# A change to a kernel

A Trainium2 kernel in raw Bass. Each change is traced through the code before it is run; then its result is given, and at the end why.

## The inputs

From the reference program:

~~~python
kernel_name = 'mk_adaln_d1_jaxref_r8_6d5e88'
~~~

The reference program's inputs, by name, type and shape:

~~~text
L0_attn_x: float32 [32, 256, 128]
L0_attn_Wq1: float32 [128, 128]
L0_attn_bq1: float32 [128]
L0_attn_Wk1: float32 [128, 128]
L0_attn_bk1: float32 [128]
L0_attn_Wk2: float32 [128, 128]
L0_attn_bk2: float32 [128]
L0_attn_Wproj: float32 [128, 128]
L0_attn_bproj: float32 [128]
L0_ffn_centroids: float32 [8, 128]
L0_ffn_ln_g: float32 [8, 128]
L0_ffn_ln_b: float32 [8, 128]
L0_ffn_W1: float32 [8, 128, 512]
L0_ffn_b1: float32 [8, 512]
L0_ffn_W2: float32 [8, 512, 128]
L0_ffn_b2: float32 [8, 128]
L0_c: float32 [32, 128]
L0_wmod: float32 [128, 768]
~~~

## The kernel

This version passes the check below. Parts that the changes do not touch are left out, as marked.

~~~python
import math
from contextlib import ExitStack
import numpy as np
import concourse.bass as bass
from concourse import mybir
P = 128
F32 = mybir.dt.float32
BF16 = mybir.dt.bfloat16
I32 = mybir.dt.int32
ALU = mybir.AluOpType
ACT = mybir.ActivationFunctionType
AX = mybir.AxisListType
LN_EPS = 1e-5
CUM_EPS = 1e-6
MA_SLOPE = 0.02
MA_K = 0.02
LN_SCALE = 2.0 ** -44
LN_SHIFT = -44 * 0.6931471805599453
def build_block(nc, x, Wq1, bq1, Wk1, bk1, Wk2, bk2, Wproj, bproj, centroids, ln_g, ln_b,
                W1, b1, W2, b2, cond, wmod, out):
    B, L, D = x.shape
    E, _, F = W1.shape
    T = B * L
    NT = T // P
    CS = 2
    CT = CS * L
    CN = CT // P
    NC = T // CT
    GT = 2 * CN
    NG = NT // GT
    FT = 2 * P
    FS = FT // P
    FC = F // P
    RS = T + FT
    W = D + 1
    RW = W + 2 * D
    NV = 2 + FC
    XR = 8
    RR = 8
    UR = 12
    FR = 9
    IR = 16
    WR = 3
    G1 = 5
    N1 = G1 * GT * P // FT - E + 1
    NF = T // FT - E + 1
    N2 = NF - N1
    NB = (T - NF * FT) // P + E - 1
    NJ = NF + (NB + 1) // 2
    NE = NF + NB
    ISQ = float(D) ** -0.5
    KAPPA = MA_SLOPE * ISQ
    STEPS = NC + 6
# ... lines 54 to 56 left out
    rows_dram = nc.dram_tensor("expert_rows", (E * RS + FT, RW), F32, kind="Internal").ap()
    gates_dram = nc.dram_tensor("gates_rows", (2, B, D), F32, kind="Internal").ap()
    shift_dram = nc.dram_tensor("shift_rows", (3, B, D), BF16, kind="Internal").ap()
    with ExitStack() as ctx:
        def sb(name, shape, dt=F32):
            return ctx.enter_context(nc.sbuf_tensor(name, shape, dt))
        def sem(name):
            return ctx.enter_context(nc.semaphore(name))
# ... lines 65 to 67 left out
        bank = [ctx.enter_context(nc.psum_tensor(f"bank{i}", [P, 512], F32)) for i in range(8)]
        ps_t, ps_q, ps_k, ps_k2, ps_proj, ps_h, ps_gate, ps_rank = bank
        ident = sb("ident", [P, P])
        lower = sb("lower", [P, P], BF16)
# ... lines 72 to 120 left out
        def carve(shape):
            a, n = used[0], int(np.prod(shape))
            used[0] += n
            assert used[0] <= 12 * CT
            names = " ".join("abcd"[:len(shape)])
            return shared[:, a:a + n].rearrange(f"p ({names}) -> p {names}", **dict(zip("abcd", shape)))
# ... lines 127 to 129 left out
        SR = carve([CS, L])
# ... lines 131 to 136 left out
        h2T = sb("h2T", [P, 2, CT])
        rows_flat = sb("rows", [P, RR * CN * RW])
        rows = rows_flat[:, :].rearrange("p (k t w) -> p k t w", k=RR, t=CN)
        xbn = sb("xbn", [P, CN, 6])
        zbn = sb("zbn", [P, CN, 6])
        mv = sb("mv", [P, STEPS, 2, CN, 2])
        lnv = sb("lnv", [P, STEPS, 2, CN])
# ... lines 144 to 186 left out
        IN_X = XR * CN * D // (FS * RW)
        full_x = x_flat[:, 0:IN_X * FS * RW].rearrange("p (k s w) -> p k s w", k=IN_X, s=FS)
        full_own = sb("full", [P, FR - IN_X, FS, RW])
        def full(m):
            k = m % FR
            return full_x[:, k, :, :] if k < IN_X else full_own[:, k - IN_X, :, :]
# ... lines 193 to 212 left out
        s_bnx = sem("x_bn"); s_agx = sem("x_aggr"); s_vx = sem("x_var_eps"); s_rx = sem("x_rstd"); s_negm = sem("neg_mean")
        s_bnz = sem("z_bn"); s_agz = sem("z_aggr")
        s_lnv = sem("ln_var"); s_rstd = sem("rstd_ready")
        s_xh = sem("xh_ready"); s_xT = sem("xT_psum"); s_hT = sem("hT_ready")
# ... lines 217 to 221 left out
        s_S2 = sem("S2_ready"); s_M = sem("M_ready")
        s_proj = sem("x1_psum"); s_x1 = sem("x1_ready")
        s_zz = sem("zz_ready"); s_zT = sem("zT_psum"); s_h2T = sem("h2T_ready")
        s_lg = sem("logits_psum"); s_h2 = sem("h2_psum"); s_row = sem("rows_ready")
        s_rt = sem("route_steps"); s_oh = sem("onehot_ready"); s_rank = sem("rank_psum")
        s_sm = sem("slot_products"); s_slot = sem("slots_ready")
        s_tok = sem("token_numbers")
        s_fill = [sem(f"rows_filled{i}") for i in range(RR)]
        s_scat = [sem(f"rows_scattered{i}") for i in range(RR)]
        s_total = sem("totals_psum"); s_plan = sem("plan_steps"); s_planned = sem("plan_ready")
        s_first = sem("first_counts_read"); s_done = sem("first_tiles_of_expert")
# ... lines 233 to 241 left out
        def wait(eng, s, value):
            if value > 0:
                eng.wait_ge(s, value)
        def in_a(c):
            return 0 <= c < NC
        def in_b(j):
            return 0 <= j < NJ
        def scattered(eng, c):
            wait(eng, s_scat[c % RR], 16 * CN * (c // RR))
        def parts(j):
            return range(FS) if j < NF else range(min(FS, NB - FS * (j - NF)))
        def entry(j, t):
            return j if j < NF else NF + FS * (j - NF) + t
        def rows_so_far(j):
            return FS * (j + 1) if j < NJ - 1 else FS * j + len(parts(j))
        def expert_of(eng, j, t=0):
            return eng.value_load(plan[0:1, entry(j, t), 0:1], min_val=0, max_val=E - 1)
        def w1_of(j, t):
            if j < NF:
                return w1_full[:, j % WR, :]
            return w1_block[:, FS * ((j - NF) % WR) + t, :]
        def landed(n, ring):
            return 16 * sum(1 if m < NF else len(parts(m)) for m in range(n % ring, n + 1, ring))
        def hidden_at(j, f):
            if j >= NF and f == FC - 1:
                return ps_h[:, 0:FT]
            return (ps_k2, ps_proj)[f // 2][:, (f % 2) * FT:(f % 2 + 1) * FT]
        def bias_adds(u):
            return 0 if u < 0 else u + 1 if u < NF else NF + sum(len(parts(m)) for m in range(NF, u + 1))
        def rows_loaded(eng, n):
            eng.wait_ge(s_full[n % FR], landed(n, FR))
        def of_expert(table, e, lo, hi):
            return table[:, bass.ds(e, 1), lo:hi].rearrange("p o d -> p (o d)")
        block = ctx.enter_context(nc.Block())
        @block.sync
        def _(sp):
            def load_x(c):
                sp.dma_start(x_in[:, c % XR, :, :], xt[:, c * CN:(c + 1) * CN, :]).then_inc(s_x[c % XR], 16)
            def seqs_of(which, lo, n):
                return (gates_dram[which, lo:lo + n, :].rearrange("s d -> (s d)").partition_broadcast(P)
                        .rearrange("p (s d) -> p s d", s=n))
# ... lines 283 to 308 left out
            def fill(c):
                scattered(sp, c)
                for t in range(L // P):
                    sp.dma_start(rows[:, c % RR, :, W + D:RW].rearrange("p (s t) d -> p s t d", s=CS)[:, :, t, :],
                                 seqs_of(1, c * CS, CS)).then_inc(s_fill[c % RR], 16)
            for c in range(NC + 1):
                if in_a(c):
                    fill(c)
                m = c + 7
                if XR <= m < NC:
                    sp.wait_ge(s_proj, m - XR + 1)
                    load_x(m)
                if c % 2 == 0 and c // 2 < FC:
# ... lines 322 to 335 left out
            sp.wait_ge(s_pad_out, 16 * (E + 1))
            for k in range(RR):
                sp.wait_ge(s_scat[k], 16 * CN * len(range(k, G1 * GT // CN, RR)))
            sp.wait_ge(s_planned, 1)
            for i in range(-3, NJ):
# ... lines 341 to 346 left out
                if in_b(m):
                    if m == N1:
                        for k in range(RR):
                            sp.wait_ge(s_scat[k], 16 * CN * (NC // RR))
                        sp.wait_ge(s_planned, 2)
                    if m == NF:
                        sp.wait_ge(s_planned, 4)
                    if m < IN_X:
                        sp.wait_ge(s_proj, NC - XR + ((m + 1) * FS * RW - 1) // (CN * D) + 1)
                    wait(sp, b_u, m - FR + 1)
                    wait(sp, b_ids, m - FR + 1)
# ... lines 358 to 375 left out
        def _(pool):
# ... lines 377 to 393 left out
            def first_rstd(a):
                pool.wait_ge(s_agx, CN * (a + 1))
                pool.tensor_scalar(veps[:, a, :], mv[:, a, 0, :, 1], LN_EPS, None, ALU.add).then_inc(s_vx, 1)
                pool.wait_ge(s_vx, a + 1)
                pool.tensor_tensor(rstd[:, a, 0, :], veps[:, a, :], neg_half[:, :], ALU.pow).then_inc(s_rx, 1)
                pool.wait_ge(s_rx, a + 1)
            def normalise_x(a):
                if a >= 4:
                    pool.wait_ge(s_rstd, a - 3)
                pool.wait_ge(s_negm, a + 1)
                wait(pool, s_xT, a - 1)
                wait(pool, s_SR, a - 2)
                for t in range(CN):
                    pool.tensor_scalar(xh[:, a % 2, t, :], x_in[:, a % XR, t, :], negm[:, a, 0, t:t + 1],
                                       rstd[:, a, 0, t:t + 1], ALU.add, ALU.mult).then_inc(s_xh, 1)
            def normalise_z(y):
                pool.wait_ge(s_rstd, y + 3)
                pool.wait_ge(s_negm, y + 7)
                wait(pool, s_zT, y - 1)
                for t in range(CN):
                    pool.tensor_scalar(zz[:, y % 2, t, :], rows[:, y % RR, t, W:W + D], negm[:, y + 6, 1, t:t + 1],
                                       rstd[:, y + 6, 1, t:t + 1], ALU.add, ALU.mult).then_inc(s_zz, 1)
            def gate_weights(c):
                if c % 2 == 0:
                    pool.wait_ge(s_ga, 16 * (c // 2 + 1))
                if c == 0:
                    pool.wait_ge(s_wT, 2)
                pool.tensor_tensor(wg[:, CS * c:CS * c + CS, :], wg[:, CS * c:CS * c + CS, :],
                                   wT[:, 3:4, :].to_broadcast([P, CS, D]), ALU.mult).then_inc(s_wg, 1)
            def shift_split():
                pool.wait_ge(s_gate, 2)
                pool.wait_ge(s_params, 16)
                pool.tensor_tensor(shift_f[:, 0, :], gates[:, 0, :], bproj_bc[:, :], ALU.mult).then_inc(s_split, 1)
                for n in range(2):
                    pool.wait_ge(s_split, 1 + 2 * n)
                    pool.tensor_copy(shift_bf[:, n, :], shift_f[:, n, :]).then_inc(s_split, 1)
                    pool.wait_ge(s_split, 2 + 2 * n)
                    pool.tensor_tensor(shift_f[:, n + 1, :], shift_f[:, n, :], shift_bf[:, n, :], ALU.subtract
                                       ).then_inc(s_split, 1)
                pool.wait_ge(s_split, 5)
                pool.tensor_copy(shift_bf[:, 2, :], shift_f[:, 2, :]).then_inc(s_split, 1)
            def number_rows(c):
                scattered(pool, c)
                pool.tensor_copy(rows[:, c % RR, :, D:W].bitcast(I32),
                                 token_no[:, c * CN:(c + 1) * CN].unsqueeze(2)).then_inc(s_tok, 1)
            def scatter(c, tiles):
                if tiles[0] == 0:
                    pool.wait_ge(s_tok, c + 1)
                    pool.wait_ge(s_row, c + 1)
                    pool.wait_ge(s_fill[c % RR], 32 * (c // RR + 1))
                    pool.wait_ge(s_slot, c // 2 + 1)
                for t in tiles:
                    pool.indirect_dma_start(rows_dram, bass.IndirectOffsetOnAxis(
                        ap=slots[:, c * CN + t:c * CN + t + 1], axis=0),
                        rows[:, c % RR, t, :], None).then_inc(s_scat[c % RR], 16)
            for c in range(-3, NC - 1):
                a, y, s = c + 3, c - 2, c - 5
# ... lines 451 to 499 left out
            def take_ids(u):
                rows_loaded(pool, u)
                if u == 0:
                    pool.wait_ge(s_dconst, 13)
                if u == NF:
                    pool.wait_ge(s_planned, 5)
                wait(pool, s_uout[(u - IR) % UR], 16 * FS * ((u - IR) // UR + 1))
                n = len(parts(u))
                pool.tensor_tensor(ids[:, u % IR, 0:n], full(u)[:, 0:n, D:W].bitcast(I32)
                                   .rearrange("p s w -> p (s w)"), twice_i[:, u, 0:n], ALU.add).then_inc(b_ids, 1)
            def store(u):
                k = u % UR
                pool.wait_ge(b_ids, u + 1)
                pool.wait_ge(b_u, u + 1)
                for t in parts(u):
                    pool.indirect_dma_start(out_rows, bass.IndirectOffsetOnAxis(ap=ids[:, u % IR, t:t + 1], axis=0),
                                            u_sb[:, k, t, :], None, bounds_check=T - 1,
                                            oob_is_err=False).then_inc(s_uout[k], 16)
# ... lines 518 to 533 left out
        def _(pe):
            def keep_going(n):
                for _ in range(n):
                    pe.transpose(ps_rank[:, 0:P], ident[:, :], ident[:, :])
# ... lines 538 to 544 left out
            for n, part in enumerate((0, 1, 3, 4)):
                mm = pe.matmul(ps_proj[:, n * B:(n + 1) * B], wmod_sb[:, part * D:(part + 1) * D], condT[:, :],
                               start=True, stop=True)
            mm.then_inc(s_modp, 1)
            keep_going(3)
            pe.wait_ge(s_w, 64)
            for n in range(4):
                mm = pe.transpose(ps_q[:, n * P:(n + 1) * P], w_raw[:, n, :], ident[:, :])
            mm.then_inc(s_wTp, 1)
            def gate_products():
                for n, part in enumerate((2, 5)):
                    mm = pe.matmul(ps_gate[0:B, n * D:(n + 1) * D], condT[:, :], wmod_sb[:, part * D:(part + 1) * D],
                                   start=True, stop=True)
                mm.then_inc(s_gatep, 1)
            def tables():
                pe.wait_ge(s_cent_in, 16)
                pe.transpose(ps_h[:, 0:E], cent_raw[:, :], ident[0:E, 0:E]).then_inc(s_centp, 1)
                pe.wait_ge(s_iota, 3)
                pe.wait_ge(s_const, 6)
                pe.matmul(ps_rank[:, :], ones_bf[0:1, :], base_bf[:, :, :].rearrange("p t e -> p (t e)"),
                          start=True, stop=True, skip_group_check=True)
            def ranks(g):
                pe.wait_ge(s_oh, g + 1)
                wait(pe, s_sm, g)
                if g in (G1, NG - 1):
                    pe.wait_ge(s_first, 1 if g == G1 else 2)
                oh = onehot[:, g % 2, :, :]
                mm = pe.matmul(ps_rank[:, g * GT * E:(g + 1) * GT * E], lower[:, :],
                               oh.rearrange("p t e -> p (t e)"), start=False, stop=True, skip_group_check=True)
                for t in range(GT):
                    first = g * GT + t + 1
                    if first < NT:
                        mm = pe.matmul(ps_rank[:, first * E:].rearrange("p (t e) -> p t e", e=E), ones_bf[:, :],
                                       oh[:, t:t + 1, :].to_broadcast([P, NT - first, E]), start=False, stop=True, skip_group_check=True)
                mm.then_inc(s_rank, 1)
            def transposed(dst, src):
                for t in range(CN):
                    mm = pe.transpose(dst[:, t * P:(t + 1) * P], src(t), ident[:, :])
                return mm
            def turn_z(z):
                pe.wait_ge(s_zz, CN * (z + 1))
                if z < NC - 3:
                    wait(pe, s_hT, 2 * (z + 6) if z + 6 < NC else 2 * NC)
                else:
                    pe.wait_ge(s_Sc, NC)
                    pe.wait_ge(s_h2T, 2 * z)
                transposed(ps_t if z < NC - 3 else ps_k, lambda t: zz[:, z % 2, t, :]).then_inc(s_zT, 1)
            def logits(z):
                pe.wait_ge(s_h2T, 2 * (z + 1))
                if z == 0:
                    pe.wait_ge(s_cent, 1)
                    pe.wait_ge(s_gate, 2)
                wait(pe, s_oh, z // 2)
                if z == 7:
                    pe.wait_ge(s_par, 1)
                for t in range(CN):
                    at = ((z % 2) * CN + t) * E
                    mm = pe.matmul(ps_gate[:, at:at + E], h2T[:, z % 2, t * P:(t + 1) * P], centT[:, :],
                                   start=True, stop=True)
                mm.then_inc(s_lg, 1)
                if z == 6:
                    pe.wait_ge(s_params, 64)
                    for n in range(NV):
                        mm = pe.transpose(ps_gate[:, GT * E + n * E:GT * E + (n + 1) * E],
                                          params[:, n * D:(n + 1) * D], ident[0:E, 0:E])
                    mm.then_inc(s_parp, 1)
            def turn_back(z):
                wait(pe, s_row, z)
                transposed(ps_h, lambda t: h2T[:, z % 2, t * P:(t + 1) * P]).then_inc(s_h2, 1)
            def keys(n):
                pe.wait_ge(s_hT, 2 * (n + 1))
                wait(pe, s_Sc, n)
                if n == 0:
                    pe.wait_ge(s_wT, 2)
                pe.matmul(ps_k[:, :], wT[:, 0, :], hT[:, n % 3, :, :].rearrange("p s l -> p (s l)"),
                          start=True, stop=True).then_inc(s_kp, 1)
            def queries(q):
                if q == 0:
                    keep_going(3)
                wait(pe, s_S2, q)
                pe.matmul(ps_k2[:, :], wT[:, 2, :], hT[:, q % 3, :, :].rearrange("p s l -> p (s l)"),
                          start=True, stop=True).then_inc(s_k2p, 1)
                wait(pe, s_M, q)
                pe.matmul(ps_q[:, :], wT[:, 1, :], hT[:, q % 3, :, :].rearrange("p s l -> p (s l)"),
                          start=True, stop=True).then_inc(s_qp, 1)
            for c in range(-3, NC):
                a, n, q, z = c + 3, c + 2, c + 1, c - 3
                if in_a(z):
                    turn_z(z)
                if in_a(c):
                    wait(pe, s_x1, c)
                    if c == 0:
                        pe.wait_ge(s_mod, 4)
                        pe.wait_ge(s_shift, 16)
                    pe.matmul(ps_proj[:, :], ident[:, :], x_in[:, c % XR, :, :].rearrange("p t d -> p (t d)"),
                              start=True, stop=False)
                    pe.matmul(ps_proj[:, :].rearrange("p (s t d) -> p s t d", s=CS, t=L // P), ones_bf[0:3, :],
                              shift_in[:, CS * c:CS * c + CS, :].unsqueeze(2).to_broadcast([3, CS, L // P, D]),
                              start=False, stop=False)
                    pe.wait_ge(s_Oar, c + 1)
                    pe.wait_ge(s_wg, c + 1)
                    for t in range(CN):
                        s, l = t * P // L, t * P % L
                        pe.matmul(ps_proj[:, t * P:(t + 1) * P], Oar[:, c % 2, s, l:l + P], wg[:, CS * c + s, :],
                                  start=False, stop=False)
                if in_a(z):
                    logits(z)
                    turn_back(z)
                if in_a(n):
                    keys(n)
                if c == -2:
                    queries(0)
                if in_a(q) and q > 0:
                    queries(q)
                if c == NC - 1:
                    turn_z(NC - 3)
                if in_a(c):
                    pe.wait_ge(s_M, c + 1)
                    for t in range(CN):
                        s, l = t * P // L, t * P % L
                        mm = pe.matmul(ps_proj[:, t * P:(t + 1) * P], Mp[:, c % 2, s, l:l + P], wg[:, CS * c + s, :],
                                       start=False, stop=(t == CN - 1))
                    mm.then_inc(s_proj, 1)
                if in_a(a):
                    wait(pe, s_hT, 2 * a)
                    wait(pe, s_h2T, 2 * max(0, z + 1))
                    for t in range(CN):
                        if a == 0 or t == 0:
                            pe.wait_ge(s_xh, CN * a + t + 1 if a == 0 else CN * (a + 1))
                        mm = pe.transpose(ps_t[:, t * P:(t + 1) * P], xh[:, a % 2, t, :], ident[:, :])
                    mm.then_inc(s_xT, 1)
                if c == -3:
                    gate_products()
                    keep_going(5)
                if c == -1:
                    tables()
                g = c - 4
                if g % 2 == 0 and 0 <= g // 2 < NG:
                    ranks(g // 2)
            def hidden(j):
                pe.wait_ge(b_zT, j + 1)
                pe.wait_ge(s_w1[j % WR], landed(j, WR))
                wait(pe, b_hidA, j)
                for f in range(FC):
                    if f == FC - 1:
                        wait(pe, b_hidD, j - NF)
                    if j == 0 and f == 2:
                        pe.wait_ge(s_x1, NC)
                    if j < NF:
                        mm = pe.matmul(hidden_at(j, f), w1_of(j, 0)[:, f * P:(f + 1) * P], zT[:, j % 2, :],
                                       start=True, stop=True)
                    else:
                        for t in parts(j):
                            mm = pe.matmul(hidden_at(j, f)[:, t * P:(t + 1) * P], w1_of(j, t)[:, f * P:(f + 1) * P],
                                           zT[:, j % 2, t * P:(t + 1) * P], start=True, stop=True)
                    mm.then_inc(b_l1, 1)
            def turn_tile(n):
                pe.wait_ge(b_z, rows_so_far(n))
                wait(pe, b_zT, n)
                pe.wait_ge(s_h2T, 2 * (NC - 3))
                for t in parts(n):
                    mm = pe.transpose(ps_t[:, t * P:(t + 1) * P], bz[:, n % 2, t, :], ident[:, :])
                mm.then_inc(b_zTp, 1)
            def expert_out(o):
                k = o % 2
                wait(pe, b_bias, bias_adds(o - 2))
                pe.wait_ge(b_hidA, o + 1)
                wait(pe, b_hidD, o - NF + 1)
                if o < NF:
                    e = expert_of(pe, o)
                for t in parts(o):
                    if o >= NF:
                        e = of_blocks[entry(o, t) - NF]
                    for f in range(FC):
                        mm = pe.matmul((ps_q, ps_k)[k][:, t * D:(t + 1) * D], hid[:, k, f, t * P:(t + 1) * P],
                                       of_expert(w2_all, e, f * D, (f + 1) * D),
                                       start=(f == 0), stop=(f == FC - 1))
                mm.then_inc(b_y, 1)
            of_blocks = []
            pe.wait_ge(s_experts, 16 * FC)
            pe.wait_ge(s_planned, 1)
            turn_tile(0)
            logits(NC - 3)
            turn_back(NC - 3)
            turn_tile(1)
            for j in range(0, NJ + 1):
                if in_b(j):
                    hidden(j)
                if in_b(j + 1) and j > 0:
                    turn_tile(j + 1)
                if j == 0:
                    turn_z(NC - 2)
                    ranks(NG - 2)
                if j in (1, 2):
                    logits(NC - 3 + j)
                    turn_back(NC - 3 + j)
                if j == 1:
                    turn_z(NC - 1)
# ... lines 743 to 759 left out
        def _(act):
# ... lines 761 to 774 left out
            def sum_of(o):
                act.wait_ge(s_proj, o + 1)
                scattered(act, o)
                act.activation(rows[:, o % RR, :, W:W + D], ps_proj[:, :].rearrange("p (t d) -> p t d", t=CN),
                               ACT.Copy).then_inc(s_x1, 1)
            def turned_z(z):
                act.wait_ge(s_zT, z + 1)
                wait(act, s_h2, z - 1)
                src = ps_t if z < NC - 3 else ps_k
                for s in range(CS):
                    act.activation(h2T[:, z % 2, s * L:(s + 1) * L], src[:, s * L:(s + 1) * L], ACT.Identity,
                                   bias=mod[:, 2, z * CS + s:z * CS + s + 1],
                                   scale=mod[:, 3, z * CS + s:z * CS + s + 1]).then_inc(s_h2T, 1)
            def rows_of(z):
                act.wait_ge(s_h2, z + 1)
                act.activation(rows[:, z % RR, :, 0:D], ps_h[:, :].rearrange("p (t d) -> p t d", t=CN),
                               ACT.Copy).then_inc(s_row, 1)
            def minus_means(i, kinds):
                if i == 4:
                    act.wait_ge(s_negm, 4)
                act.activation(negm[:, i, kinds, :], mv[:, i, kinds, :, 0], ACT.Copy, scale=-1.0).then_inc(s_negm, 1)
            def rstd_of(y):
                i = y + 6
                act.wait_ge(s_agz, CN * (y + 1))
                minus_means(i, slice(1, 2))
                act.activation(lnv[:, i, 1, :], mv[:, i, 1, :, 1], ACT.Ln, bias=epsv[:, :]).then_inc(s_lnv, 1)
                act.wait_ge(s_lnv, y + 3)
                act.activation(rstd[:, i, 1, :], lnv[:, i, 1, :], ACT.Exp, scale=-0.5).then_inc(s_rstd, 1)
            def turned_x(n):
                act.wait_ge(s_xT, n + 1)
                wait(act, s_E, n - 2)
                for s in range(CS):
                    act.activation(hT[:, n % 3, s, :], ps_t[:, s * L:(s + 1) * L], ACT.Identity,
                                   bias=mod[:, 0, n * CS + s:n * CS + s + 1],
                                   scale=mod[:, 1, n * CS + s:n * CS + s + 1]).then_inc(s_hT, 1)
            def logs(q):
                act.wait_ge(s_Kc, q + 1)
                wait(act, s_SR, q - 1)
                act.activation(lnK[:, q % 2, :, :], Kc[:, :, :], ACT.Ln, scale=LN_SCALE, bias=epsk[:, :]
                               ).then_inc(s_ln, 1)
            def inverse(q):
                act.wait_ge(s_ln, q + 1)
                act.activation(lnK[:, q % 2, :, :], lnK[:, q % 2, :, :], ACT.Exp, scale=-1.0,
                               bias=lnbias[:, :]).then_inc(s_R, 1)
            def exps(n):
                act.wait_ge(s_kp, n + 1)
                act.activation(ps_k[:, :], ps_k[:, :], ACT.Exp, bias=bias[:, 0:1]).then_inc(s_K, 1)
            def tanhs(q):
                act.wait_ge(s_k2p, q + 1)
                act.activation(ps_k2[:, :], ps_k2[:, :], ACT.Tanh, bias=bias[:, 2:3],
                               scale=0.5 * MA_K * ISQ).then_inc(s_t2, 1)
                act.wait_ge(s_qp, q + 1)
                act.activation(ps_q[:, :], ps_q[:, :], ACT.Tanh, bias=bias[:, 1:2], scale=0.5).then_inc(s_tq, 1)
            def rstd_of_tile(v):
                n = len(parts(v))
                act.wait_ge(b_aggr, rows_so_far(v))
                wait(act, b_rstd, v - 3)
                act.activation(blnv[:, v % 4, 0:n], bmv[:, v % 4, 0:n, 1], ACT.Ln, bias=epsv[:, :]).then_inc(b_lnv, 1)
                act.wait_ge(b_lnv, v + 1)
                wait(act, b_z, FS * (v - 3))
                act.activation(brstd[:, v % 4, 0:n], blnv[:, v % 4, 0:n], ACT.Exp, scale=-0.5).then_inc(b_rstd, 1)
# ... lines 836 to 888 left out
                    tanhs(q)
                if c == -1:
                    act.wait_ge(s_centp, 1)
                    act.activation(centT[:, :], ps_h[:, 0:E], ACT.Copy).then_inc(s_cent, 1)
            def relu(j, e, f):
                act.wait_ge(b_l1, FC * j + (2, 2, 4, 4)[f])
                r = act.activation(hid[:, j % 2, f, :], hidden_at(j, f), ACT.Relu, bias=par[:, 2 + f, bass.ds(e, 1)])
                if f == FC - 1:
                    r.then_inc(b_hidA, 1)
            def relu_of_blocks(j, experts, f):
                act.wait_ge(b_l1, FC * j + (2, 2, 3)[f])
                for t in parts(j):
                    r = act.activation(hid[:, j % 2, f, t * P:(t + 1) * P], hidden_at(j, f)[:, t * P:(t + 1) * P],
                                       ACT.Relu, bias=par[:, 2 + f, bass.ds(experts[t], 1)])
                if f == FC - 2:
                    r.then_inc(b_hidA, 1)
            def norm_of_expert(n):
                if n == N1:
                    act.wait_ge(s_planned, 2)
                if n == NF:
                    act.wait_ge(s_planned, 4)
                experts = [expert_of(act, n, t) for t in (range(1) if n < NF else parts(n))]
                act.wait_ge(b_zTp, n + 1)
                wait(act, b_l1, FC * (n - 1))
                for t, e in enumerate(experts):
                    h = slice(0, FT) if n < NF else slice(t * P, (t + 1) * P)
                    z = act.activation(zT[:, n % 2, h], ps_t[:, h], ACT.Identity, bias=par[:, 1, bass.ds(e, 1)],
                                       scale=par[:, 0, bass.ds(e, 1)])
                z.then_inc(b_zT, 1)
                return experts
            act.wait_ge(s_par, 1)
            act.wait_ge(s_planned, 1)
            turned_z(NC - 3)
            rstd_of(NC - 2)
            experts = [norm_of_expert(0)]
            sum_of(NC - 1)
            experts.append(norm_of_expert(1))
            rows_of(NC - 3)
            rstd_of(NC - 1)
            for j in range(0, NJ):
                if in_b(j + 2):
                    rstd_of_tile(j + 2)
                now = experts[j]
                wait(act, b_y, j - 1)
                if j < NF:
                    for f in range(FC):
                        relu(j, now[0], f)
                else:
                    relu_of_blocks(j, now, 0)
                    relu_of_blocks(j, now, 1)
                if in_b(j + 1) and j > 0:
                    experts.append(norm_of_expert(j + 1))
                if j >= NF:
                    relu_of_blocks(j, now, 2)
                if j in (0, 1):
                    turned_z(NC - 2 + j)
                if j in (1, 2):
                    rows_of(NC - 3 + j)
        @block.vector
        def _(dve):
            dve.memset(seq_mask[:, :], 1.0).then_inc(s_dconst, 1)
            for k in range(2):
                dve.memset(Mp[:, k, :, 0:1], 0.0).then_inc(s_dconst, 1)
            dve.memset(lnbias[:, :], LN_SHIFT + math.log(2.0 / KAPPA)).then_inc(s_dconst, 1)
            dve.memset(epsv[:, :], LN_EPS).then_inc(s_dconst, 1)
            dve.memset(epsk[:, :], CUM_EPS * LN_SCALE).then_inc(s_dconst, 1)
            dve.memset(ones_e[:, :], 1.0).then_inc(s_dconst, 1)
            dve.memset(limit[:, E:E + 1], float(E * RS)).then_inc(s_dconst, 1)
            dve.memset(shift[:, 0:1], float(FT)).then_inc(s_dconst, 1)
            dve.memset(twice_i[:, 0:NF, :], 0).then_inc(s_dconst, 1)
            dve.memset(row_mask[:, :, :], 1.0).then_inc(s_dconst, 1)
            dve.wait_ge(s_dconst, 11)
            dve.memset(row_mask[:, :, 0:1], 0.0).then_inc(s_dconst, 1)
            dve.memset(seq_mask[:, :].rearrange("p (s l) -> p s l", s=CS)[:, :, 0:1], 0.0).then_inc(s_dconst, 1)
            def x_stats(a, t):
                if t == 0:
                    dve.wait_ge(s_x[a % XR], 16 * (a // XR + 1))
                    wait(dve, s_agx, CN * a)
                dve.bn_stats(xbn[:, t, :], x_in[:, a % XR, t, :]).then_inc(s_bnx, 1)
            def x_means(a, t):
                if t == 0:
                    dve.wait_ge(s_bnx, CN * (a + 1))
                dve.bn_aggr(mv[:, a, 0, t, :], xbn[:, t, :]).then_inc(s_agx, 1)
            def z_stats(o, t):
                if t == 0:
                    dve.wait_ge(s_x1, o + 1)
                    wait(dve, s_agz, CN * o)
                dve.bn_stats(zbn[:, t, :], rows[:, o % RR, t, W:W + D]).then_inc(s_bnz, 1)
            def z_means(o, t):
                if t == 0:
                    dve.wait_ge(s_bnz, CN * (o + 1))
                dve.bn_aggr(mv[:, o + 6, 1, t, :], zbn[:, t, :]).then_inc(s_agz, 1)
            def route(g, step):
                lg = ps_gate[:, 0:GT * E].rearrange("p (t e) -> p t e", e=E)
                if step == 0:
                    dve.wait_ge(s_lg, 2 * (g + 1))
                    wait(dve, s_rt, 3 * g)
                    dve.tensor_reduce(top[:, :], lg, AX.X, ALU.max).then_inc(s_rt, 1)
                if step == 1:
                    dve.wait_ge(s_rt, 3 * g + 1)
                    wait(dve, s_oh, g)
                    dve.tensor_tensor(is_top[:, :, :], lg, top[:, :].unsqueeze(2).to_broadcast([P, GT, E]),
                                      ALU.is_equal).then_inc(s_rt, 1)
                if step == 2:
                    dve.wait_ge(s_rt, 3 * g + 2)
                    dve.tensor_tensor_scan(nth[:, :, :].rearrange("p t e -> p (t e)"),
                                           row_mask[:, :, :].rearrange("p t e -> p (t e)"),
                                           is_top[:, :, :].rearrange("p t e -> p (t e)"), 0.0, ALU.mult, ALU.add).then_inc(s_rt, 1)
                if step == 3:
                    dve.wait_ge(s_rt, 3 * g + 3)
                    wait(dve, s_sm, g - 1)
                    wait(dve, s_rank, g - 1)
                    dve.scalar_tensor_tensor(out=onehot[:, g % 2, :, :], in0=nth[:, :, :], scalar=1.0, in1=is_top[:, :, :],
                                             op0=ALU.is_equal, op1=ALU.mult).then_inc(s_oh, 1)
            def place(g, step):
                if step == 0:
                    dve.wait_ge(s_rank, g + 1)
                    dve.wait_ge(s_oh, g + 1)
                    wait(dve, s_slot, g)
                    dve.tensor_tensor(slot_m[:, :, :], ps_rank[:, g * GT * E:(g + 1) * GT * E]
                                      .rearrange("p (t e) -> p t e", e=E), onehot[:, g % 2, :, :],
                                      ALU.mult).then_inc(s_sm, 1)
                if step == 1:
                    dve.wait_ge(s_sm, g + 1)
                    dve.tensor_reduce(slots[:, g * GT:(g + 1) * GT], slot_m[:, :, :], AX.X, ALU.add).then_inc(s_slot, 1)
            def k_sum(q):
                dve.wait_ge(s_K, q + 1)
                wait(dve, s_ln, q)
                dve.tensor_tensor_scan(Kc[:, :, :].rearrange("p s l -> p (s l)"), seq_mask[:, :], ps_k[:, :], 0.0,
                                       ALU.mult, ALU.add).then_inc(s_Kc, 1)
            def kv(q):
                dve.wait_ge(s_hT, 2 * (q + 1))
                dve.wait_ge(s_Kc, q + 1)
                dve.tensor_tensor(ps_k[:, :], ps_k[:, :], hT[:, q % 3, :, :].rearrange("p s l -> p (s l)"),
                                  ALU.mult).then_inc(s_KV, 1)
            def kv_sum(q):
                dve.wait_ge(s_KV, q + 1)
                wait(dve, s_SR, q)
                dve.tensor_tensor_scan(Sc[:, :, :].rearrange("p s l -> p (s l)"), seq_mask[:, :], ps_k[:, :], 0.0,
                                       ALU.mult, ALU.add).then_inc(s_Sc, 1)
            def ratio(c):
                dve.wait_ge(s_R, c + 1)
                dve.wait_ge(s_Sc, c + 1)
                wait(dve, s_Oar, c)
                dve.tensor_tensor(SR[:, :, :], Sc[:, :, :], lnK[:, c % 2, :, :], ALU.mult).then_inc(s_SR, 1)
            def o_ar(c):
                dve.wait_ge(s_tq, c + 1)
                dve.wait_ge(s_SR, c + 1)
                wait(dve, s_proj, c - 1)
                wait(dve, s_E, c - 1)
                dve.scalar_tensor_tensor(out=Oar[:, c % 2, :, :].rearrange("p s l -> p (s l)"), in0=ps_q[:, :],
                                         scalar=1.0, in1=SR[:, :, :].rearrange("p s l -> p (s l)"), op0=ALU.add,
                                         op1=ALU.mult).then_inc(s_Oar, 1)
            def error(c):
                dve.wait_ge(s_Oar, c + 1)
                wait(dve, s_KE, c)
                dve.scalar_tensor_tensor(out=Ep[:, :, 0:L - 1], in0=Oar[:, c % 2, :, 0:L - 1], scalar=-0.25 * KAPPA,
                                         in1=hT[:, c % 3, :, 1:L], op0=ALU.mult, op1=ALU.add).then_inc(s_E, 1)
            def gated_error(c):
                dve.wait_ge(s_E, c + 1)
                dve.wait_ge(s_t2, c + 1)
                k2 = ps_k2[:, :].rearrange("p (s l) -> p s l", s=CS)[:, :, 0:L - 1]
                dve.scalar_tensor_tensor(out=k2, in0=k2, scalar=1.0, in1=Ep[:, :, 0:L - 1], op0=ALU.add,
                                         op1=ALU.mult).then_inc(s_KE, 1)
            def error_sum(c):
                dve.wait_ge(s_KE, c + 1)
                wait(dve, s_M, c)
                dve.tensor_tensor_scan(S2[:, :, :].rearrange("p s l -> p (s l)"), seq_mask[:, :], ps_k2[:, :], 0.0,
                                       ALU.mult, ALU.add).then_inc(s_S2, 1)
            def o_ma(c):
                dve.wait_ge(s_S2, c + 1)
                wait(dve, s_proj, c - 1)
                dve.scalar_tensor_tensor(out=Mp[:, c % 2, :, 1:L + 1], in0=ps_q[:, :].rearrange("p (s l) -> p s l", s=CS),
                                         scalar=1.0, in1=S2[:, :, :], op0=ALU.add, op1=ALU.mult).then_inc(s_M, 1)
            def x_all(a):
                for t in range(CN):
                    x_stats(a, t)
                for t in range(CN):
                    x_means(a, t)
                if a < 4:
                    dve.wait_ge(s_agx, CN * (a + 1))
                    dve.tensor_scalar(negm[:, a, 0, :], mv[:, a, 0, :, 0], -1.0, None, ALU.mult).then_inc(s_negm, 1)
# ... lines 1071 to 1076 left out
            for n in range(4):
                dve.tensor_scalar(mod[:, n, :], ps_proj[:, n * B:(n + 1) * B], float(n % 2), None,
                                  ALU.add).then_inc(s_mod, 1)
            x_all(2)
# ... lines 1081 to 1088 left out
            def ready():
                wait(dve, s_plan, step[0])
            def made(ins):
                step[0] += 1
                ins.then_inc(s_plan, 1)
            def tiles_by(t, n):
                return t[:, 0:n].unsqueeze(2).to_broadcast([P, n, E])
            def experts_by(t, n, m):
                return t[:, 0:m].unsqueeze(1).to_broadcast([P, n, m])
            def plan_first(part):
                ready()
                if part == 0:
                    dve.wait_ge(s_rank, G1)
                    dve.wait_ge(s_iota, 11)
                    dve.tensor_tensor(count_f[:, :], ps_rank[:, G1 * GT * E:(G1 * GT + 1) * E], region[:, 0:E],
                                      ALU.subtract).then_inc(s_first, 1)
                    dve.wait_ge(s_first, 1)
                if part == 1:
                    made(dve.tensor_copy(count_i[:, :], count_f[:, :]))
                if part == 2:
                    made(dve.tensor_scalar(tiles_i[:, :], count_i[:, :], FT.bit_length() - 1, None,
                                           ALU.arith_shift_right))
                if part == 3:
                    made(dve.tensor_copy(tiles_f[:, :], tiles_i[:, :]))
                if part == 4:
                    made(dve.tensor_tensor_scan(tiles_end[:, :], ones_e[:, :], tiles_f[:, :], 0.0, ALU.mult, ALU.add))
                if part == 5:
                    made(dve.scalar_tensor_tensor(out=shift[:, 1:E + 1], in0=tiles_end[:, :], scalar=-float(FT),
                                                  in1=region[:, 1:E + 1], op0=ALU.mult, op1=ALU.add))
                if part == 6:
                    made(dve.tensor_tensor(past[:, 0:N1, :], tiles_by(tile_no, N1), experts_by(tiles_end, N1, E),
                                           ALU.is_ge))
                if part == 7:
                    made(dve.tensor_reduce(tile_e[:, 0:N1], past[:, 0:N1, :], AX.X, ALU.add))
                if part == 8:
                    made(dve.tensor_tensor(is_e[:, :, :], tiles_by(tile_e, N1), experts_by(which_no, N1, E),
                                           ALU.is_equal))
                if part == 9:
                    made(dve.tensor_tensor(is_s[:, 0:N1, :], is_e[:, :, :], experts_by(shift, N1, E), ALU.mult))
                if part == 10:
                    made(dve.tensor_reduce(row_f[:, 0:N1], is_s[:, 0:N1, :], AX.X, ALU.add))
                if part == 11:
                    made(dve.scalar_tensor_tensor(out=plan[:, 0:N1, 1], in0=tile_no[:, 0:N1], scalar=float(FT),
                                                  in1=row_f[:, 0:N1], op0=ALU.mult, op1=ALU.add))
                if part == 12:
                    dve.tensor_copy(plan[:, 0:N1, 0], tile_e[:, 0:N1]).then_inc(s_planned, 1)
                if part == 13:
                    made(dve.tensor_tensor(done[:, :], tiles_f[:, :], tiles_end[:, :], ALU.subtract))
                if part == 14:
                    made(dve.scalar_tensor_tensor(out=done[:, :], in0=done[:, :], scalar=float(N1), in1=tiles_f[:, :],
                                                  op0=ALU.add, op1=ALU.min))
                if part == 15:
                    made(dve.tensor_scalar(done[:, :], done[:, :], 0.0, None, ALU.max))
            def counts_up_to(g):
                dve.wait_ge(s_rank, g)
                dve.tensor_copy(end_b[:, :], ps_rank[:, g * GT * E:(g * GT + 1) * E]).then_inc(s_first, 1)
# ... lines 1145 to 1232 left out
                    made(dve.tensor_tensor(row_a[:, :], row_a[:, :], row_f[:, :], ALU.add))
                if part == 17:
                    made(dve.tensor_scalar(limit[:, 0:E], end_f[:, :], -float(P), None, ALU.add))
                if part == 18:
                    made(dve.tensor_tensor(to_last[:, :], limit[:, 1:E + 1], limit[:, 0:E], ALU.subtract))
                if part == 19:
                    made(dve.tensor_tensor(is_l[:, :, :], past[:, :, :], experts_by(to_last, NB, E), ALU.mult))
                if part == 20:
                    made(dve.tensor_reduce(row_l[:, :], is_l[:, :, :], AX.X, ALU.add))
                if part == 21:
                    made(dve.scalar_tensor_tensor(out=row_g[:, :], in0=row_l[:, :], scalar=limit[:, 0:1],
                                                  in1=row_a[:, :], op0=ALU.add, op1=ALU.min))
                if part == 22:
                    made(dve.tensor_reduce(tile_e[:, :], past[:, :, :], AX.X, ALU.add))
                if part == 23:
                    dve.tensor_copy(plan[:, NF:NE, 1], row_g[:, :]).then_inc(s_planned, 1)
                if part == 24:
                    dve.tensor_scalar(plan[:, NF:NE, 0], tile_e[:, :], float(E - 1), None, ALU.min
                                      ).then_inc(s_planned, 1)
                if part == 25:
                    made(dve.tensor_tensor(again[:, :], row_a[:, :], row_g[:, :], ALU.subtract))
                if part == 26:
                    made(dve.tensor_tensor(twice[:, :], again[:, :], part_no[:, 0:1].to_broadcast([P, NB]), ALU.is_gt))
                if part == 27:
                    dve.wait_ge(s_planned, 4)
                    dve.tensor_scalar(twice_i[:, NF:NJ, :].rearrange("p j s -> p (j s)")[:, 0:NB], twice[:, :], float(T),
                                      None, ALU.mult).then_inc(s_planned, 1)
            def tile_stats(n):
                rows_loaded(dve, n)
                for t in parts(n):
                    dve.bn_stats(bbn[:, n % 4, t, :], full(n)[:, t, 0:D]).then_inc(b_bn, 1)
            def tile_means(n):
                dve.wait_ge(b_bn, rows_so_far(n))
                wait(dve, b_z, FS * (n - 3))
                wait(dve, b_lnv, n - 3)
                for t in parts(n):
                    dve.bn_aggr(bmv[:, n % 4, t, :], bbn[:, n % 4, t, :]).then_inc(b_aggr, 1)
            def normalise_tile(z):
                dve.wait_ge(b_rstd, z + 1)
                wait(dve, b_zTp, z - 1)
                for t in parts(z):
                    dve.tensor_scalar(bz[:, z % 2, t, :], full(z)[:, t, 0:D], bmv[:, z % 4, t, 0:1],
                                      brstd[:, z % 4, t:t + 1], ALU.subtract, ALU.mult).then_inc(b_z, 1)
            def relu_last(j):
                experts = [expert_of(dve, j, t) for t in parts(j)]
                dve.wait_ge(b_l1, FC * (j + 1))
                wait(dve, b_y, j - 1)
                for t in parts(j):
                    r = dve.tensor_scalar(hid[:, j % 2, FC - 1, t * P:(t + 1) * P],
                                          hidden_at(j, FC - 1)[:, t * P:(t + 1) * P],
                                          par[:, 1 + FC, bass.ds(experts[t], 1)], 0.0, ALU.add, ALU.max)
                r.then_inc(b_hidD, 1)
            def bias_sum(u):
                k, y = u % UR, (ps_q, ps_k)[u % 2]
                n = len(parts(u))
                if u < NF:
                    experts = [expert_of(dve, u)]
                else:
                    experts = [expert_of(dve, u, t) for t in parts(u)]
                dve.wait_ge(b_y, u + 1)
                wait(dve, s_uout[k], 16 * FS * (u // UR))
                for t, e in enumerate(experts):
                    h = slice(0, FS) if u < NF else slice(t, t + 1)
                    m = FS if u < NF else 1
                    dve.tensor_tensor(u_sb[:, k, h, :], y[:, 0:FT].rearrange("p (s d) -> p s d", s=FS)[:, h, :],
                                      b2_bc[:, bass.ds(e, 1), :].to_broadcast([P, m, D]), ALU.add).then_inc(b_bias, 1)
            ahead = 5
            x_all(3)
            k_sum(0)
            kv(0)
            kv_sum(0)
            x_all(4)
            ratio(0)
            o_ar(0)
            error(0)
            gated_error(0)
            error_sum(0)
            o_ma(0)
            k_sum(1)
            kv(1)
            kv_sum(1)
            x_all(5)
            for c in range(1, NC):
                q, o = c + 1, c - 1
                first = c == 14
                if in_a(c):
                    ratio(c)
                if first:
                    plan_first(5)
                if in_a(q):
                    k_sum(q)
                if first:
                    plan_first(6)
                if in_a(c):
                    o_ar(c)
                if first:
                    plan_first(7)
                g = c - 5
                if g % 2 == 0 and 0 <= g // 2 < NG:
                    place(g // 2, 0)
                if in_a(q):
                    kv(q)
                if g % 2 == 0 and 0 <= g // 2 < NG:
                    place(g // 2, 1)
                if c == NC - 1:
                    tile_stats(0)
                    tile_means(0)
                if first:
                    plan_first(8)
                if in_a(c):
                    error(c)
                if first:
                    plan_first(9)
                if in_a(q):
                    kv_sum(q)
                if first:
                    plan_first(10)
                if in_a(c):
                    gated_error(c)
                if c == NC - 1:
                    tile_stats(1)
                    tile_means(1)
                if first:
                    plan_first(11)
                if c == 13:
                    plan_first(0)
                r = (c - 4) // 2
                turn = c % 2 == 0 and 0 <= r < NG
                if turn:
                    route(r, 0)
                if in_a(o):
                    z_stats(o, 0)
                    z_stats(o, 1)
                if c == 13:
                    plan_first(1)
                if in_a(c):
                    error_sum(c)
                if first:
                    plan_first(12)
                if c == 13:
                    plan_first(2)
                if turn:
                    route(r, 1)
                if in_a(o):
                    z_stats(o, 2)
                    z_stats(o, 3)
                if c == 13:
                    plan_first(3)
                if in_a(c):
                    o_ma(c)
                if c == NC - 1:
                    dve.wait_ge(s_b2, 16)
                    normalise_tile(0)
                if turn:
                    route(r, 2)
                if c == 13:
                    plan_first(4)
                if in_a(o):
                    z_means(o, 0)
                    z_means(o, 1)
                if in_a(o):
                    z_means(o, 2)
                    z_means(o, 3)
                a = c + ahead
                if turn:
                    route(r, 3)
                if in_a(a) and c >= 0:
                    x_stats(a, 0)
                    x_stats(a, 1)
                if in_a(a) and c >= 0:
                    x_stats(a, 2)
                    x_stats(a, 3)
                    for t in range(CN):
                        x_means(a, t)
            normalise_tile(1)
            for t in range(CN):
                z_stats(NC - 1, t)
            for t in range(CN):
                z_means(NC - 1, t)
            for j in range(-1, NJ + 2):
                u, z, n = j - 2, j + 2, j + 3
                k = u % UR
                n_u = len(parts(u)) if in_b(u) else 0
                plans = j in (4, 5)
                at = 8 * (j - 4)
                if in_b(u):
                    if u == N1:
                        dve.wait_ge(s_planned, 2)
                    if u == NF:
                        dve.wait_ge(s_planned, 4)
                    bias_sum(u)
                if j == -1:
                    route(NG - 2, 0)
                if j == 3:
                    route(NG - 1, 1)
                if j == 4:
                    place(NG - 1, 0)
                if in_b(n):
                    tile_stats(n)
                if j == -1:
                    route(NG - 2, 1)
                if j == 1:
                    place(NG - 2, 0)
                    counts_up_to(NG - 1)
                if j == 3:
                    route(NG - 1, 2)
                if j == 4:
                    place(NG - 1, 1)
                if plans:
                    plan_full(at)
                if in_b(u):
                    dve.wait_ge(b_bias, bias_adds(u))
                    dve.tensor_tensor(u_sb[:, k, 0:n_u, :], u_sb[:, k, 0:n_u, :], full(u)[:, 0:n_u, 0:D],
                                      ALU.add).then_inc(b_sum, 1)
                for part in range(5 * (j - 7), min(5 * (j - 6), 28)) if j >= 7 else ():
                    plan_blocks(part)
                if plans:
                    plan_full(at + 1)
                if in_b(n):
                    tile_means(n)
                if j == -1:
                    route(NG - 2, 2)
                if j == 1:
                    place(NG - 2, 1)
                if plans:
                    plan_full(at + 2)
                if j in (0, 1, 2):
                    plan_first(13 + j)
                if in_b(u):
                    dve.wait_ge(b_sum, u + 1)
                    dve.tensor_tensor(u_sb[:, k, 0:n_u, :], u_sb[:, k, 0:n_u, :], full(u)[:, 0:n_u, W + D:RW],
# ... lines 1464 to 1486 left out
_INS = ['L0_attn_x', 'L0_attn_Wq1', 'L0_attn_bq1', 'L0_attn_Wk1', 'L0_attn_bk1', 'L0_attn_Wk2', 'L0_attn_bk2',
        'L0_attn_Wproj', 'L0_attn_bproj', 'L0_ffn_centroids', 'L0_ffn_ln_g', 'L0_ffn_ln_b', 'L0_ffn_W1',
        'L0_ffn_b1', 'L0_ffn_W2', 'L0_ffn_b2', 'L0_c', 'L0_wmod']
_OUTS = [((32, 256, 128), 'float32')]
def kernel(**inputs):
# ... lines 1492 to 1497 left out
    for name in _INS:
        a = _np.ascontiguousarray(inputs[name])
        arrays[f"in_{name}_dram"] = a
        args.append(nc.dram_tensor(f"in_{name}_dram", a.shape, _mybir.dt.from_np(a.dtype), kind="ExternalInput").ap())
    for i, (shape, dtype) in enumerate(_OUTS):
        dt = _mybir.dt.from_np(_np.dtype(dtype))
        args.append(nc.dram_tensor(f"out_{i}_dram", shape, dt, kind="ExternalOutput").ap())
# ... lines 1505 to 1509 left out
~~~

## The check

Each version is built for the chip and then run in the instruction-level simulator with its race detector on. The run must end, and the outputs must be finite and agree with the reference within bounds. A version can fail by a data race, a semaphore race, a deadlock, NaN or inf, wrong values, a read of memory that it has not written, or a refusal by the build. The simulator fills memory that was never written with NaN and refuses most reads of bytes that still belong to an earlier tile.

## Change 1, to the kernel above

~~~diff
--- before.py
+++ after.py
@@ -633,6 +633,7 @@
                     turn_z(z)
                 if in_a(c):
                     wait(pe, s_x1, c)
+                    wait(pe, s_bnz, CN * c)
                     if c == 0:
                         pe.wait_ge(s_mod, 4)
                         pe.wait_ge(s_shift, 16)
@@ -971,9 +972,9 @@
                 dve.bn_aggr(mv[:, a, 0, t, :], xbn[:, t, :]).then_inc(s_agx, 1)
             def z_stats(o, t):
                 if t == 0:
-                    dve.wait_ge(s_x1, o + 1)
+                    dve.wait_ge(s_proj, o + 1)
                     wait(dve, s_agz, CN * o)
-                dve.bn_stats(zbn[:, t, :], rows[:, o % RR, t, W:W + D]).then_inc(s_bnz, 1)
+                dve.bn_stats(zbn[:, t, :], ps_proj[:, t * D:(t + 1) * D]).then_inc(s_bnz, 1)
             def z_means(o, t):
                 if t == 0:
                     dve.wait_ge(s_bnz, CN * (o + 1))
@@ -1315,6 +1316,8 @@
             for c in range(1, NC):
                 q, o = c + 1, c - 1
                 first = c == 14
+                for t in range(CN):
+                    z_stats(o, t)
                 if in_a(c):
                     ratio(c)
                 if first:
@@ -1360,9 +1363,6 @@
                 turn = c % 2 == 0 and 0 <= r < NG
                 if turn:
                     route(r, 0)
-                if in_a(o):
-                    z_stats(o, 0)
-                    z_stats(o, 1)
                 if c == 13:
                     plan_first(1)
                 if in_a(c):
@@ -1373,9 +1373,6 @@
                     plan_first(2)
                 if turn:
                     route(r, 1)
-                if in_a(o):
-                    z_stats(o, 2)
-                    z_stats(o, 3)
                 if c == 13:
                     plan_first(3)
                 if in_a(c):
~~~

### Trace

1. Hunks in order.
 - PE main loop: adds `wait(pe, s_bnz, CN * c)` after `wait(pe, s_x1, c)`, ahead of the `start=True` matmul into bank `ps_proj`.
 - `z_stats`: the wait becomes `dve.wait_ge(s_proj, o + 1)` in place of `s_x1`. The source becomes `ps_proj[:, t * D:(t + 1) * D]` in place of `rows[:, o % RR, t, W:W + D]`. `zbn` and the `s_bnz` increment stay.
 - DVE loop head: all four `z_stats(o, t)` calls move in front of `ratio(c)`.
 - The two mid-loop pairs of `z_stats` go. The tail call `z_stats(NC - 1, t)`, after `normalise_tile(1)`, is untouched in the text but now has the new body.

2. Sizes. The output shape gives B=32, L=256, D=128, so T=8192, NT=64, CT=512, CN=4, NC=16. `ps_rank` holds NT*E columns in 512, so E=8. FT=256, NF=32-8+1=25. The tuple `(2, 2, 4, 4)[f]` fits FC=4. A chunk in `ps_proj` is CN*D=512 fp32, one whole 2 KiB bank on 128 partitions. Slice t is columns 128t to 128t+127, the same values that `sum_of` copies to `rows[..., W:W + D]`.

3. Is the new operand legal and the value right? VectorE may read fp32 from PSUM and here takes only one PSUM tensor input. `s_proj` is raised by the last Mp matmul of the chunk, and matmuls complete in order, so the whole bank holds x1 at that time. The `ACT.Copy` in `sum_of` has no scale, so the numbers are the same. This closes on `mm.then_inc(s_proj, 1)`.

4. Main-loop overwrite. At PE c=1, the waits are `s_x1 >= 1` and `s_bnz >= 4`; four `bn_stats` of o=0 have then finished reading. At c=8 they are 8 and 32; at c=15, 15 and 60. The start matmul therefore cannot pass either reader. At c=0 both values are zero and `wait` skips them; the earlier reader is the DVE `mod` group, closed by `s_mod, 4`. The main loop is covered.

5. Can the earlier position of `z_stats` deadlock? At DVE c=1 it needs `s_proj >= 1`. PE at c=0 needs `s_M >= 1`, from `o_ma(0)` before the loop; `keys(2)` needs `s_Sc >= 2`, from `kv_sum(1)` before the loop; `queries(1)` needs `s_S2 >= 1`, from `error_sum(0)`. At c=8 it needs `s_proj >= 8`: PE c=7 needs `s_M >= 8` (`o_ma(7)`, previous trip), `keys(9)` needs `s_Sc >= 9` (`kv_sum(8)`, previous trip), and `logits(4)` needs `s_oh >= 2`, from `route(1, 3)` at trip 6. At c=15 PE c=14 needs `s_M >= 15`, from trip 14. The `s_bnz` wait at PE c=14 is 56, from `z_stats(13)` at DVE trip 14, which comes before `o_ma(14)`, so no cycle. The ACT and Pool main loops are partly left out; the printed waits show no cycle.

6. `zbn` reuse: `z_stats(o, 0)` keeps `wait(dve, s_agz, CN * o)`, and `z_means(o - 1)` was issued in the previous trip. `z_means(o)` still waits `s_bnz` of 4(o+1). No problem there.

7. Which waits went with `s_x1`? Pool `normalise_z(y)` reads `rows`, written by ACT `sum_of(y)`. Formerly `s_x1` to `s_bnz` to `s_agz` to ACT to `s_rstd` carried that order. Now only ACT's own queue order between `sum_of(y)` and `rstd_of(y)` remains; the Trainium skill calls that queue strict FIFO, but the main-loop placement of both is left out, so no finding rests on it.

8. What do ACT and DVE do once `s_proj` reaches o+1? `sum_of(o)` waits `act.wait_ge(s_proj, o + 1)` and reads all of `ps_proj`. `z_stats(o, 0)` now waits `dve.wait_ge(s_proj, o + 1)` and reads columns of the same bank on the same partitions. Neither waits for the other: the former `s_x1` link between them has gone. The Trainium skill's PSUM page says that a ScalarE read beside a VectorE read of one bank and quadrant raises `PSUM_COLLISION`, and that colliding readers mostly get wrong data. This starts at o=0 and recurs for each chunk. Whether the simulator counts two reads as a conflict is not established by the printed lines, so a write against a read is sought as well.

9. The tail. Who next writes `ps_proj` after chunk 15? `hidden(0)` with f=2: `hidden_at(0, 2)` is `ps_proj[:, 0:256]`, and f=3 is `ps_proj[:, 256:512]`. Its guard is `pe.wait_ge(s_x1, NC)`. The added `s_bnz` wait lies inside `if in_a(c)` with c at most 15, so it stops at 60. Nothing printed on PE asks for `s_bnz >= 64`.

10. Is `z_stats(15)` ordered before that write some other way?
 - `hidden(0)` waits `b_zT >= 1`, from `norm_of_expert(0)`, which waits `b_zTp >= 1`, from `turn_tile(0)`, which waits `b_z >= 2`, from `normalise_tile(0)` in trip c=15. All of this precedes `z_stats(15)` on DVE.
 - `turn_tile(1)` waits `b_z >= 4`, from `normalise_tile(1)`, the instructions just in front of `z_stats(15)`.
 - `s_x1 >= 16` comes from `sum_of(15)`, whose wait is `s_proj >= 16`. ACT's earlier `rstd_of(14)` needs `s_agz >= 60`, which is chunk 14 only. `rstd_of(15)` follows later and PE does not wait on it there.
 - `logits(13)` and `turn_back(13)` need `s_h2T`, `s_oh` and `s_row`, all of older chunks; `route(6, ...)` is later on DVE.
 - `s_w1[0]` is a load semaphore and `b_hidA` has a zero target.
 So every path ends at `normalise_tile(1)` or before it. The four `bn_stats` of chunk 15 may run while PE writes hidden values over columns 0 to 511 of the bank.

11. Before the change this spot was safe, because `z_stats(15)` read SBUF `rows` and only `sum_of(15)` read the bank, covered by `s_x1 >= NC`. The new reader has no counterpart in that guard, so a write against a read stands unordered, and if PE gets ahead the statistics would also be of hidden activations.

12. Weighing. Chunk values, operand legality, the main-loop overwrite and the waits for progress hold. Two faults remain, both unordered access to `ps_proj`: the simultaneous ACT and DVE reads from the first chunk on, and the unguarded PE write in `hidden(0)` against the last `z_stats`. The second is missing an ordering whatever the timing, so a race detector has it even if the reads alone are tolerated. Wrong values would only be a consequence. The forecast is a data race on the PSUM bank.

Verdict before the run: it fails with a data race (chance of passing: 4 in 100).

### Result

The version failed with a data race.

~~~text
PsumBankConflict: PSUM bank conflict (core 0): Activation READ(bank4) and the earlier DVE READ(bank4) both use PSUM bank 4, partitions 0-31, and nothing orders them: the earlier instruction is DVE instruction #88 and engine Activation is only synchronized with DVE instructions through #76.
Prior Instruction I-8951 : DVE BNStats out=[dt.float32@zbn_set+18:[[24, 128], [1, 6]]] in=[dt.float32@bank4_set+384:[[512, 128], [1, 128]]]  update:S[z_bn]++1
Current Instruction I-5874 : ACT Activation wait:S[x1_psum]>=1 out=[dt.float32@rows_set+129:[[12320, 128], [385, 4], [1, 128]]] in=[dt.float32@bank4_set:[[512, 128], [1, 512]], 0, 1, 0] func=ActivationFunctionType.Copy  update:S[x1_ready]++1
~~~

## Trying a fix

Step 8 found it: the `bank4+384` read is `z_stats(0, 3)`, the Activation awaiting `x1_psum>=1` is `sum_of(0)`, ordered through DVE #76, not #88. Making `sum_of` wait for `s_bnz` orders both reads and, through `s_x1`, closes step 10's tail gap without delaying `z_stats` behind ACT.

~~~diff
--- before.py
+++ after.py
@@ -776,4 +776,5 @@
             def sum_of(o):
                 act.wait_ge(s_proj, o + 1)
+                act.wait_ge(s_bnz, CN * (o + 1))
                 scattered(act, o)
                 act.activation(rows[:, o % RR, :, W:W + D], ps_proj[:, :].rearrange("p (t d) -> p t d", t=CN),
~~~

Four `bn_stats` per chunk make the count 4(o+1), 64 at the end. `s_x1 >= NC` then covers both readers before `hidden(0)` writes. Later `s_bnz` increments follow the counted ones through `s_agz`. The new risk is a deadlock: after `o_ma(o)`, DVE needs nothing from ACT before `z_stats(o)` in the loop; for chunk 15 it needs `b_rstd >= 2`, issued in left-out ACT lines before the tail. A hidden dependence on the lost `s_x1` wait remains possible. Chance of passing: 87 in 100.

The patched version passed the check.

The run confirms that the added `s_bnz` wait removes the reported fault; it did not test the tail guard apart, and the patched version was not run on a chip. The patch cures the fault, keeps the early PSUM reads and gives up `sum_of` starting beside `z_stats`. PE's `s_bnz` wait is now redundant. "DVE needs nothing from ACT" is false for chunk 0: `k_sum(1)` waits `s_K >= 2`. The left-out `b_rstd` placement was inferred.

## Why change 1 failed

The deciding rule comes from the message and the Trainium skill's PSUM page: two engines may not use one bank and quadrant at once, reads included. Before the change `z_stats` read `rows` in SBUF and waited `dve.wait_ge(s_x1, o + 1)`, so ACT alone read each chunk's x1 from the bank.

A chip would be harmed whenever the reads overlap, in the way that step 8 gives. This kernel was not run on one.

The trace in hindsight. Step 8 decided it; its open doubt, whether two reads count as a conflict, is settled by the message: they do. One step is too strong: step 7 says that only ACT's queue order remains, but at even trips c from 4 to 14 `route(r, 0)` waits for `logits(c - 3)`, which PE issues after `wait(pe, s_x1, c)`, so `z_means(c - 1)` and the `s_rstd` that follows it still come after `sum_of(c - 1)` there. No finding rested on it.

Step 12 leaned more on the second fault, `hidden(0)` writing `ps_proj` against `z_stats(15)`; the message reports the first, at chunk 0. The second was not run to, but the printed waits support it: in the failing version `s_x1 >= 16` covers only ACT's reader. In the patched version `sum_of(15)` waits for `s_bnz >= 64` before it raises `s_x1`, so the same PE wait covers both readers.

Steps 5 and 7 lean partly on left-out ACT and Pool loops, as both say.

To carry over. When a change moves a VectorE read from an SBUF copy back to the PSUM bank and quadrant that ScalarE is copying, check that those two readers are ordered, directly or through other waits, and that the next TensorE write there is ordered after the new reader.
